# A change to a kernel

A Trainium2 kernel in raw Bass. Each change is traced through the code before it is run; then its result is given, and at the end why.

## The inputs

The reference program's inputs, by name, type and shape:

~~~text
x: float32 [2, 2048, 512]
ctx_1024: float32 [2, 77, 512]
g_xattn: float32 [1]
g_ffn: float32 [1]
L0_xattn_w_q: float32 [512, 512]
L0_xattn_w_k: float32 [512, 512]
L0_xattn_w_v: float32 [512, 512]
L0_xattn_w_o: float32 [512, 512]
L0_ffn_W_fc: float32 [2048, 512]
L0_ffn_ln_w: float32 [2048]
L0_ffn_ln_b: float32 [2048]
L0_ffn_W_proj: float32 [512, 2048]
~~~

## The kernel

This version passes the check below. Parts that the changes do not touch are left out, as marked.

~~~python
import concourse.bass as bass
from concourse import mybir
from contextlib import ExitStack
P = 128
B, T, D = 2, 2048, 512
S = 77
NH, HD = 16, 32
HF = 2048
DB = D // P
HB = HF // P
NP = T // P
HS = NH * S
NJ = -(-HS // P)
HPB = P // HD
VW = HD + 1
NCHUNK = 16
CW = 2 * HF * D // P // NCHUNK
GT = 4
NG = 2 * NP // GT
LN_EPS = 1e-5
GAMMA_EPS = 1e-6
X_SCALE = 2.0 ** 11
W_SCALE = 2.0 ** 15
Q_SHIFT = 2.0 ** -20
P_SCALE = 2.0 ** 12
G_SCALE = 2.0 ** 6
QKV_ORDER = ((0, 0), (0, 1), (1, 0))
def heads_of(j):
    return P * j // S, min((P * j + P - 1) // S, NH - 1)
def rows_of(j):
    return min(P, HS - P * j)
def build(nc, x, ctx_t, wq_t, wk_t, wv_t, wo_t, w_ffn, lnw, lnb, gates, out):
    f32, f16, bf16 = mybir.dt.float32, mybir.dt.float16, mybir.dt.bfloat16
    ALU = mybir.AluOpType
    ACT = mybir.ActivationFunctionType
    AX = mybir.AxisListType
# ... lines 37 to 39 left out
    blocks = "(k p) n -> p k n"
    keep = ExitStack()
    with keep:
        def sb(stack, name, shape, dt=f32):
            return stack.enter_context(nc.sbuf_tensor(name, shape, dt))
        def bank(stack, name, n=1):
            return stack.enter_context(nc.psum_tensor(name, [P, n * 512], f32))
        def sem(name):
            return keep.enter_context(nc.semaphore(name))
# ... lines 49 to 68 left out
        NT = 2 * NP
# ... lines 70 to 76 left out
        aseq, ve_ready, rs_ready, xn_ready = (sem("a_" + n) for n in ("ln_seq", "ve_ready", "rs_ready", "xn_ready"))
# ... lines 78 to 81 left out
        def norm_x(i):
            for s in range(2):
                last = nc.vector.bn_stats(st[:, s, :], xs[:, ds(i, 1), s, :].rearrange("p a n -> p (a n)"))
            last.then_inc(aseq, 1)
            nc.vector.wait_ge(aseq, 2 * i + 1)
            nc.vector.memset(pad[:], 0.0)
            for s in range(2):
                last = nc.vector.bn_aggr(mv[:, s, :], st[:, s, :])
            last.then_inc(aseq, 1)
            nc.vector.wait_ge(aseq, 2 * i + 2)
            nc.vector.tensor_scalar(ve[:], mv[:, :, 1], LN_EPS, X_SCALE ** -2, ALU.add, ALU.mult).then_inc(ve_ready, 1)
        def scale_x(i):
            nc.vector.wait_ge(rs_ready, i + 1)
            for s in range(2):
                nc.vector.tensor_scalar(xn[:, s, :], xs[:, ds(i, 1), s, :].rearrange("p a n -> p (a n)"),
                                        mv[:, s, 0:1], rs[:, s:s + 1], ALU.subtract, ALU.mult).then_inc(xn_ready, 1)
        def norm_group(g):
            for tt in range(GT):
# ... lines 100 to 108 left out
        def scale_group(g):
            nc.vector.wait_ge(g_rs_ready, g + 1)
            for tt in range(GT):
                nc.vector.tensor_scalar(g_xn[:, tt, :], xs_tiles[:, ds(GT * g + tt, 1), :].rearrange("p a n -> p (a n)"),
                                        g_mv[:, tt, 0:1], g_rs[:, tt:tt + 1], ALU.subtract, ALU.mult).then_inc(g_xn_ready, 1)
        wsc = sb(keep, "wsc", [P, HB])
        parts = sb(keep, "parts", [P, HB, 6], bf16)
# ... lines 116 to 118 left out
        with att:
# ... lines 120 to 127 left out
            psum = att.enter_context(nc.psum_tensor("psum", [P, 8 * 512], f32))
# ... lines 129 to 132 left out
            def transpose_x(i, s, to):
                nc.tensor.wait_ge(xn_ready, 2 * i + s + 1)
                for k in range(DB):
                    last = nc.tensor.transpose(to[:, k * P:(k + 1) * P], xn[:, s, k * P:(k + 1) * P], ident[:])
                last.then_inc(xt_prod, 1)
            def project_q(i, half, to, blocks=(0, 1)):
                nc.tensor.wait_ge(xt_ready, 2 * i + 2)
                for t in (2 * half + k for k in blocks):
                    for n, (a, b) in enumerate(QKV_ORDER):
                        for k in range(DB):
                            last = nc.tensor.matmul(to[:, (t % 2) * 2 * P:(t % 2 + 1) * 2 * P],
                                                    wq[:, a, k, t * P:(t + 1) * P], xt[:, b, k, :],
                                                    start=(n == 0 and k == 0), stop=(n == 2 and k == DB - 1))
                if 1 in blocks:
                    last.then_inc(q_prod, 1)
            def scores(i, s):
                nc.tensor.wait_ge(q_ready, 2 * i + 2)
                for t in range(DB):
                    c0, c1 = t * HPB * S, (t + 1) * HPB * S
                    cut = [c0] + [c for c in (512, 1024) if c0 < c < c1] + [c1]
                    for lo, hi in zip(cut, cut[1:]):
                        for n, (a, b) in enumerate(QKV_ORDER):
                            last = nc.tensor.matmul(sc_ps[:, lo:hi], q[:, a, t, s * P:(s + 1) * P], kd[:, b, s, lo:hi],
                                                    start=(n == 0), stop=(n == 2))
                last.then_inc(sc_prod, 1)
            def x_high(i, s, bank_):
                nc.scalar.wait_ge(xt_prod, 2 * i + s + 1)
                nc.scalar.copy(xt[:, 0, :, s * P:(s + 1) * P],
                               bank_[:, :].rearrange("p (k n) -> p k n", k=DB)).then_inc(xt_hi, 1)
            def x_low(i, s, bank_):
                nc.vector.wait_ge(xt_hi, 2 * i + s + 1)
                nc.vector.tensor_tensor(xt[:, 1, :, s * P:(s + 1) * P], bank_[:, :].rearrange("p (k n) -> p k n", k=DB),
                                        xt[:, 0, :, s * P:(s + 1) * P], ALU.subtract).then_inc(xt_ready, 1)
            def q_high(i, half, bank_):
                nc.scalar.wait_ge(q_prod, 2 * i + half + 1)
                nc.scalar.mul(q[:, 0, 2 * half:2 * half + 2, :],
                              bank_[:, :].rearrange("p (t n) -> p t n", t=2), Q_SHIFT).then_inc(q_hi, 1)
            def q_low(i, half, bank_):
                nc.vector.wait_ge(q_hi, 2 * i + half + 1)
                nc.vector.scalar_tensor_tensor(q[:, 1, 2 * half:2 * half + 2, :].rearrange("p t n -> p (t n)"),
                                               bank_[:, :], Q_SHIFT,
                                               q[:, 0, 2 * half:2 * half + 2, :].rearrange("p t n -> p (t n)"),
                                               ALU.mult, ALU.subtract).then_inc(q_ready, 1)
            tmp = ExitStack()
            with tmp:
                wraw = wt[:].rearrange("p k n -> p (k n)").bitcast(f32).rearrange("p (w k n) -> p w k n", w=4, k=DB)
                wq_r, wo_r, wk_r, wv_r = (wraw[:, n] for n in range(4))
                cx = sb(tmp, "cx", [P, DB, 2 * S])
                vs = sb(tmp, "vs", [P, 2, 2, NH, VW], f16)
                spread = sb(tmp, "spread", [P, 3, NJ * P], f16)
                gate = sb(tmp, "gate", [P, 2])
                mx = sb(tmp, "mx", [P, 8])
                sc = sb(tmp, "sc", [P, 8])
                guard = sb(tmp, "guard", [P, 8])
                prod = sb(tmp, "prod", [P, 4])
                KS = 256
                k_ps = psum[:, 0:DB * KS].rearrange("p (t n) -> p t n", t=DB)[:, :, 0:2 * S]
                v_ps = psum[0:S, 1024:2048].rearrange("p (b n) -> p b n", b=2)
                ROW_BANKS = (T0, T1, X0, V0)
                X0_BANKS, Q0_BANKS, X1_BANKS = (T0, T1), (X0, V0), (psum[:, 0:512], psum[:, 512:1024])
                NJH = NJ // 2
                s_wq, s_wo, s_wk, s_wv, s_cx, s_small, s_x0 = (sem(n) for n in (
                    "wq_loaded", "wo_loaded", "wk_loaded", "wv_loaded", "ctx_loaded", "small_loaded", "x0_loaded"))
                (ident_made, spread_zero, spread_made, kd_zero, vs_zero, vs_ones, max_q, max_o, max_k, max_v, big_q, big_o, big_k,
                 big_v, k_prod, v_prod, rows_prod, rows_read_a, rows_read_v, qseq, oseq, kseq, vseq, pseq, sc_q, sc_o, sc_k, sc_v,
                 mx_zero, wq_hi, wq_split, wo_scaled, wo_hi, kd_hi, kd_lo, vs_hi, vs_lo, th_done) = (sem("s_" + n) for n in (
                    "ident_made", "spread_zeroed", "spread_made", "kd_zeroed", "vs_zeroed", "vs_ones", "max_wq", "max_wo", "max_k",
                    "max_v", "big_wq", "big_wo", "big_k", "big_v", "k_product", "v_product", "rows_product", "rows_read_act",
                    "rows_read_dve", "wq_seq", "wo_seq", "k_seq", "v_seq", "scales_seq", "wq_scale", "wo_scale", "k_scale",
                    "v_scale", "mx_zeroed", "wq_hi", "wq_split", "wo_scaled", "wo_hi", "kd_hi", "kd_lo", "vs_hi", "vs_lo",
                    "tanh_made"))
                def kd_grid(part, h):
                    return kd[HD * h:HD * (h + 1), part].rearrange("p b (t q s) -> p b t q s", t=DB, q=HPB)[:, :, :, h, :]
                def k_rows(h):
                    return k_ps[HD * h:HD * (h + 1)].rearrange("p t (b s) -> p b t s", b=2)
                ROWS = [(part, b, half) for part in range(2) for b in range(2) for half in range(2)]
                with nc.Block() as block:
                    @block.sync
                    def _(sp):
                        sp.dma_start(cx[:], ctx_t.rearrange(blocks, p=P)).then_inc(s_cx, 16)
                        sp.dma_start(wq_r, wq_t.rearrange(blocks, p=P)).then_inc(s_wq, 16)
                        sp.dma_start(xs[:, 0], x_v[:, 0]).then_inc(s_x0, 16)
                        sp.dma_start(wk_r, wk_t.rearrange(blocks, p=P)).then_inc(s_wk, 16)
                        sp.dma_start(wo_r, wo_t.rearrange(blocks, p=P)).then_inc(s_wo, 16)
                        sp.dma_start(lnw_s[:], lnw).then_inc(s_small, 16)
                        sp.dma_start(lnb_s[:], lnb).then_inc(s_small, 16)
                        sp.dma_start(gate[:], gates).then_inc(s_small, 16)
                        sp.dma_start(wv_r, wv_t.rearrange(blocks, p=P)).then_inc(s_wv, 16)
                        sp.dma_start(xs[:, 1], x_v[:, 1]).then_inc(s_x1, 16)
                        sp.dma_start(xs[:, 2], x_v[:, 2]).then_inc(x_in, 16)
                    @block.gpsimd
                    def _(pool):
                        g = nc.gpsimd
                        g.memset(ident[:], 0.0)
                        g.memset(ones[:], 1.0)
                        g.memset(neg_half[:], -0.5)
                        g.memset(vs[:], 0.0).then_inc(vs_zero, 1)
                        pool.wait_ge(vs_zero, 1)
                        g.affine_select(out=ident[:], in_=ident[:], compare_op=ALU.not_equal, fill=1.0, base=0,
                                        pattern=[[-1, P]], channel_multiplier=1).then_inc(ident_made, 1)
                        g.memset(vs[:, 0, :, :, HD:VW], W_SCALE).then_inc(vs_ones, 1)
                        for part in range(2):
                            g.memset(kd[:, part].bitcast(f32), 0.0).then_inc(kd_zero, 1)
                        def rstd(i):
                            pool.wait_ge(ve_ready, i + 1)
                            g.tensor_tensor(rs[:], ve[:], neg_half[:, 0:2], ALU.pow).then_inc(rs_ready, 1)
                        def all_max(c0, c1):
                            return g.partition_all_reduce(big[:, c0:c1], mx[:, c0:c1], P, bass.bass_isa.ReduceOp.absmax)
                        pool.wait_ge(max_q, 1)
                        all_max(0, 1).then_inc(big_q, 1)
                        rstd(0)
                        pool.wait_ge(max_o, 2)
                        all_max(1, 3).then_inc(big_o, 1)
                        pool.wait_ge(max_k, 1)
                        all_max(3, 4).then_inc(big_k, 1)
                        rstd(1)
                        pool.wait_ge(max_v, 1)
                        all_max(4, 5).then_inc(big_v, 1)
                        pool.wait_ge(wo_hi, 1)
                        g.tensor_tensor(wo[:, 1].rearrange("p k n -> p (k n)"), wo_r.rearrange("p k n -> p (k n)"),
                                        wo[:, 0].rearrange("p k n -> p (k n)"), ALU.subtract)
                        rstd(2)
                    @block.tensor
                    def _(pe):
                        mm = nc.tensor.matmul
                        pe.wait_ge(s_cx, 16)
                        pe.wait_ge(s_wk, 16)
                        for t in range(DB):
                            for k in range(DB):
                                last = mm(k_ps[:, t, :], wk_r[:, k, t * P:(t + 1) * P], cx[:, k, :],
                                          start=(k == 0), stop=(k == DB - 1))
                        last.then_inc(k_prod, 1)
                        pe.wait_ge(ident_made, 1)
                        transpose_x(0, 0, X0_BANKS[0])
                        transpose_x(0, 1, X0_BANKS[1])
                        pe.wait_ge(s_wv, 16)
                        for b in range(2):
                            for k in range(DB):
                                last = mm(v_ps[:, b, :], cx[:, k, b * S:(b + 1) * S], wv_r[:, k, :],
                                          start=(k == 0), stop=(k == DB - 1))
                        last.then_inc(v_prod, 1)
                        pe.wait_ge(wq_split, 1)
                        project_q(0, 0, Q0_BANKS[0])
                        project_q(0, 1, Q0_BANKS[1])
                        pe.wait_ge(kd_lo, HPB)
                        transpose_x(1, 0, X1_BANKS[0])
                        transpose_x(1, 1, X1_BANKS[1])
                        pe.wait_ge(spread_made, 1)
                        pe.wait_ge(q_ready, 2)
                        for n, (part, b, half) in enumerate(ROWS):
                            pe.wait_ge(*((vs_hi, 1) if part == 0 else (vs_lo, 1)))
                            if n >= 4:
                                pe.wait_ge((rows_read_a, rows_read_v)[half], n // 2 - 1)
                            for j in range(NJH * half, NJH * (half + 1)):
                                for slot in range(3):
                                    h = min(heads_of(j)[0] + slot, NH - 1)
                                    last = mm(ROW_BANKS[n % 4][:, (3 * (j - NJH * half) + slot) * VW:][:, 0:VW],
                                              spread[0:S, slot, P * j:P * (j + 1)], vs[0:S, part, b, h, :], start=True, stop=True)
                            last.then_inc(rows_prod, 1)
                        pe.wait_ge(xt_ready, 4)
                        scores(0, 0)
                    @block.scalar
                    def _(act):
                        a = nc.scalar
                        act.wait_ge(sc_q, 1)
                        a.activation(wq[:, 0], wq_r, ACT.Copy, scale=sc[:, 0:1]).then_inc(wq_hi, 1)
                        x_high(0, 0, X0_BANKS[0])
                        x_high(0, 1, X0_BANKS[1])
                        act.wait_ge(sc_k, 1)
                        act.wait_ge(kd_zero, 2)
                        for h in range(HPB):
                            a.activation(kd_grid(0, h), k_rows(h), ACT.Copy,
                                         scale=sc[HD * h:HD * (h + 1), 3:4]).then_inc(kd_hi, 1)
                        act.wait_ge(s_small, 48)
                        a.activation(th[:], gate[:], ACT.Tanh).then_inc(th_done, 1)
                        act.wait_ge(sc_o, 1)
                        a.activation(wo_r, wo_r, ACT.Copy, scale=sc[:, 1:2]).then_inc(wo_scaled, 1)
                        act.wait_ge(wo_scaled, 1)
                        a.copy(wo[:, 0], wo_r).then_inc(wo_hi, 1)
                        act.wait_ge(sc_v, 1)
                        act.wait_ge(vs_ones, 1)
                        a.activation(vs[0:S, 0, :, :, 0:HD], v_ps.rearrange("p b (h c) -> p b h c", c=HD), ACT.Copy,
                                     scale=sc[0:S, 4:5]).then_inc(vs_hi, 1)
                        q_high(0, 0, Q0_BANKS[0])
                        q_high(0, 1, Q0_BANKS[1])
                        x_high(1, 0, X1_BANKS[0])
                        x_high(1, 1, X1_BANKS[1])
                        for n, (part, b, half) in enumerate(ROWS):
                            if half == 0:
                                act.wait_ge(rows_prod, n + 1)
                                a.copy(vd[:, part, b, 0:NJH].rearrange("p j c -> p (j c)"),
                                       ROW_BANKS[n % 4][:, 0:NJH * 3 * VW]).then_inc(rows_read_a, 1)
                    @block.vector
                    def _(dve):
                        v = nc.vector
                        def scale_of(c0, c1, seq):
                            v.tensor_scalar(guard[:, c0:c1], big[:, c0:c1], 1e-30, None, ALU.max).then_inc(seq, 1)
                            dve.wait_ge(seq, 1)
                            v.reciprocal(inv[:, c0:c1], guard[:, c0:c1]).then_inc(seq, 1)
                            dve.wait_ge(seq, 2)
                            return v.tensor_scalar(sc[:, c0:c1], inv[:, c0:c1], W_SCALE, None, ALU.mult)
                        def w_low(w, raw, scale):
                            return v.scalar_tensor_tensor(w[:, 1].rearrange("p k n -> p (k n)"), raw.rearrange("p k n -> p (k n)"),
                                                          scale, w[:, 0].rearrange("p k n -> p (k n)"), ALU.mult, ALU.subtract)
                        def kd_low(h):
                            dve.wait_ge(kd_hi, h + 1)
                            for b in range(2):
                                last = v.scalar_tensor_tensor(kd_grid(1, h)[:, b], k_rows(h)[:, b], sc[HD * h:HD * (h + 1), 3:4],
                                                              kd_grid(0, h)[:, b], ALU.mult, ALU.subtract)
                            last.then_inc(kd_lo, 1)
                        def max_of(c, values):
                            return v.tensor_reduce(mx[0:values.shape[0], c:c + 1], values, AX.XY, ALU.max, apply_absolute_value=True)
                        v.memset(mx[:], 0.0).then_inc(mx_zero, 1)
                        v.memset(spread[:].bitcast(f32), 0.0).then_inc(spread_zero, 1)
                        dve.wait_ge(ident_made, 1)
                        dve.wait_ge(spread_zero, 1)
                        for j in range(NJ):
                            for slot in range(3):
                                r = S * (heads_of(j)[0] + slot) - P * j
                                r0, r1 = max(r, 0), min(r + S, P, HS - P * j)
                                if r1 > r0:
                                    last = v.tensor_copy(spread[:, slot, P * j + r0:P * j + r1], ident[:, r0 - r:r1 - r])
                        last.then_inc(spread_made, 1)
                        dve.wait_ge(mx_zero, 1)
                        dve.wait_ge(s_wq, 16)
                        max_of(0, wq_r).then_inc(max_q, 1)
                        dve.wait_ge(s_x0, 16)
                        norm_x(0)
                        dve.wait_ge(big_q, 1)
                        scale_of(0, 1, qseq).then_inc(sc_q, 1)
                        scale_x(0)
                        dve.wait_ge(wq_hi, 1)
                        w_low(wq, wq_r, sc[:, 0:1]).then_inc(wq_split, 1)
                        dve.wait_ge(s_wo, 16)
                        max_of(1, wo_r).then_inc(max_o, 1)
                        dve.wait_ge(s_small, 48)
                        v.tensor_reduce(mx[:, 2:3], lnw_s[:], AX.X, ALU.max, apply_absolute_value=True).then_inc(max_o, 1)
                        dve.wait_ge(k_prod, 1)
                        max_of(3, k_ps).then_inc(max_k, 1)
                        dve.wait_ge(big_k, 1)
                        scale_of(3, 4, kseq).then_inc(sc_k, 1)
                        x_low(0, 0, X0_BANKS[0])
                        x_low(0, 1, X0_BANKS[1])
                        dve.wait_ge(s_x1, 16)
                        norm_x(1)
                        dve.wait_ge(big_o, 1)
                        scale_of(1, 3, oseq).then_inc(sc_o, 1)
                        kd_low(0)
                        kd_low(1)
                        dve.wait_ge(v_prod, 1)
                        max_of(4, v_ps).then_inc(max_v, 1)
                        kd_low(2)
                        kd_low(3)
                        scale_x(1)
                        dve.wait_ge(big_v, 1)
                        scale_of(4, 5, vseq).then_inc(sc_v, 1)
                        dve.wait_ge(vs_hi, 1)
                        for b in range(2):
                            last = v.scalar_tensor_tensor(vs[0:S, 1, b, :, 0:HD], v_ps[:, b, :].rearrange("p (h c) -> p h c", c=HD),
                                                          sc[0:S, 4:5], vs[0:S, 0, b, :, 0:HD], ALU.mult, ALU.subtract)
                        last.then_inc(vs_lo, 1)
                        q_low(0, 0, Q0_BANKS[0])
                        q_low(0, 1, Q0_BANKS[1])
                        x_low(1, 0, X1_BANKS[0])
                        x_low(1, 1, X1_BANKS[1])
                        for n, (part, b, half) in enumerate(ROWS):
                            if n == 5:
                                dve.wait_ge(x_in, 16)
                                norm_x(2)
                            if half == 1:
                                dve.wait_ge(rows_prod, n + 1)
                                v.tensor_copy(vd[:, part, b, NJH:NJ].rearrange("p j c -> p (j c)"),
                                              ROW_BANKS[n % 4][:, 0:NJH * 3 * VW]).then_inc(rows_read_v, 1)
                        scale_x(2)
                        dve.wait_ge(th_done, 1)
                        v.tensor_tensor(prod[:, 0:1], big[:, 0:1], big[:, 3:4], ALU.mult)
                        v.tensor_tensor(prod[:, 1:2], big[:, 1:2], big[:, 4:5], ALU.mult).then_inc(pseq, 1)
# ... lines 410 to 413 left out
            with run:
# ... lines 415 to 424 left out
                PW = 4
# ... lines 426 to 428 left out
                PT_BANKS = ((T0, T1, X0), (T1, X0, V0))
                PT_BLOCKS = ((0, 4), (4, 8), (8, NJ))
                PV_BANKS = ((V1, T0), (X0, V0))
                PV_BOTH = [psum[:, 512 * n:512 * (n + 2)].rearrange("p (a c) -> p a c", a=2)[:, :, 0:8 * VW].rearrange(
                    "p a (h c) -> p a h c", h=8) for n in (3, 6)]
                OT_BANKS = (T0, X0)
                O_BANKS = (T0, V0)
# ... lines 436 to 442 left out
                with nc.Block() as block:
                    @block.sync
                    def _(sp):
                        def load_x(i):
                            sp.dma_start(xs[:, ds(i, 1)], x_v[:, ds(i, 1)]).then_inc(x_in, 16)
                        def load_sum(c):
                            if c >= 2:
                                sp.wait_ge(abs_done, c - 1)
                            sp.dma_start(wf[:, c % 2], w_ffn[2 * c:2 * c + 2].rearrange("c p n -> p c n")).then_inc(wf_in[c % 2], 16)
                        def load_chunk(c, k):
                            sp.dma_start(wc[k][:], w_ffn[ds(c, 1)].rearrange("c p n -> p (c n)")).then_inc(w_in[k], 16)
                        load_x(3)
                        load_sum(0)
                        load_sum(1)
                        load_chunk(0, 0)
                        load_chunk(1, 1)
                        for c in range(2, 2 * PW):
                            sp.wait_ge(x_in, 16 * c)
                            load_x(c + 2)
                            load_sum(c)
                        with sp.Fori(2 * PW + 2, NP) as i:
                            sp.wait_ge(x_in, 16 * i - 32)
                            load_x(i)
                        with sp.Fori(0, NCHUNK // 2 - 1) as m:
                            for k in range(2):
                                sp.wait_ge(w_done, 2 * m + k + 1)
                                load_chunk(2 * m + k + 2, k)
                    @block.gpsimd
                    def _(pool):
                        g = nc.gpsimd
                        def carry_wait():
                            g.tensor_tensor(pool_pad[:], neg_half[:, 0:1], neg_half[:, 1:2], ALU.mult)
                        def rstd(i):
                            pool.wait_ge(ve_ready, i + 1)
                            g.tensor_tensor(rs[:], ve[:], neg_half[:, 0:2], ALU.pow).then_inc(rs_ready, 1)
                        def ternarize(m, k):
                            i = 2 * m + k
                            pool.wait_ge(w_in[k], 16 * m + 16)
                            carry_wait()
                            g.tensor_copy(tc[:], thr_c[:, ds(i, 1), :].rearrange("p a b -> p (a b)")).then_inc(t_cur, 1)
                            pool.wait_ge(t_cur, i + 1)
                            carry_wait()
                            g.tensor_scalar(wa[:], wc[k][:], tc[:, 0:1], None, ALU.is_gt)
                            g.tensor_scalar(wb[:], wc[k][:], tc[:, 1:2], None, ALU.is_lt).then_inc(w_cmp, 1)
                            pool.wait_ge(w_cmp, i + 1)
                            g.tensor_tensor(wt[:, ds(i, 1), :].rearrange("p a n -> p (a n)"), wa[:], wb[:],
                                            ALU.subtract).then_inc(w_done, 1)
                        for i in range(PW):
                            rstd(i + 3)
                        pool.wait_ge(thr_made, 1)
                        with pool.Fori(0, NCHUNK // 2) as m:
                            rstd(m + PW + 3)
                            ternarize(m, 0)
                            ternarize(m, 1)
                        for i in range(NCHUNK // 2 + PW + 3, NP):
                            rstd(i)
                        for k in range(2):
                            pool.wait_ge(g_ve_ready, k + 1)
                            g.tensor_tensor(g_rs[:], g_ve[:], neg_half[:, 0:GT], ALU.pow).then_inc(g_rs_ready, 1)
                    @block.tensor
# ... lines 503 to 530 left out
                        def transpose_o(i, s):
                            pe.wait_ge(normed, 2 * i + s + 1)
                            for k in range(DB):
                                last = nc.tensor.transpose(OT_BANKS[s][:, k * P:(k + 1) * P], o[:, s, k * P:(k + 1) * P], ident[:])
                            last.then_inc(ot_prod, 1)
                        def project_o(i, s):
                            pe.wait_ge(ot_ready, 2 * i + s + 1)
                            for n, (a, b) in enumerate(QKV_ORDER):
                                for k in range(DB):
                                    last = mm(O_BANKS[s][:, :], ot[:, s, a, k, :], wo[:, b, k, :],
                                              start=(n == 0 and k == 0), stop=(n == 2 and k == DB - 1))
                            last.then_inc(o_prod, 1)
                        def transpose_group(tt, to):
                            pe.wait_ge(g_xn_ready, tt + 1)
                            for k in range(DB):
                                last = nc.tensor.transpose(to[:, k * P:(k + 1) * P], g_xn[:, tt, k * P:(k + 1) * P], ident[:])
                            last.then_inc(g_xt_prod, 1)
# ... lines 548 to 603 left out
                    @block.scalar
                    def _(act):
                        a = nc.scalar
                        def exp(i, s):
                            act.wait_ge(shifted, 2 * i + s + 1)
                            a.activation(pr[:, s, 0:HS], pr[:, s, 0:HS], ACT.Exp, scale=esc[:]).then_inc(expd, 1)
                        def p_high(i, s):
                            for c, (j0, j1) in enumerate(PT_BLOCKS):
                                act.wait_ge(pt_prod, 3 * (2 * i + s) + c + 1)
                                a.mul(pt[:, s, 0, P * j0:P * j1], PT_BANKS[s][c][:, 0:P * (j1 - j0)], P_SCALE).then_inc(pt_hi, 1)
                        def o_high(i, s):
                            act.wait_ge(ot_prod, 2 * i + s + 1)
                            a.mul(ot[:, s, 0].rearrange("p k n -> p (k n)"), OT_BANKS[s][:, :], W_SCALE).then_inc(ot_hi, 1)
                        def group_high(tt, bank_):
                            act.wait_ge(g_xt_prod, tt + 1)
                            a.copy(g_xt[:, 0, :, tt * P:(tt + 1) * P], bank_.rearrange("p (k n) -> p k n", k=DB)).then_inc(g_xt_hi, 1)
                        def abs_sum(i, k):
                            act.wait_ge(wf_in[k], 16 * i + 16)
                            a.activation(wf[:, k], wf[:, k], ACT.Abs,
                                         accum_out=asum[:, 2 * i + k:2 * i + k + 1]).then_inc(abs_done, 1)
                        def one_pair(i, q_ahead=True, x_ahead=True, sums=False):
                            if not q_ahead:
                                group_high(0, V1)
                            exp(i, 0)
                            if sums:
                                abs_sum(i, 0)
                            if q_ahead:
                                q_high(i + 1, 0, V1)
                            p_high(i, 0)
                            if not q_ahead:
                                group_high(1, V0)
                            exp(i, 1)
                            if q_ahead:
                                q_high(i + 1, 1, V0)
                            p_high(i, 1)
                            o_high(i, 0)
                            if x_ahead:
                                x_high(i + 2, 0, V1)
                                x_high(i + 2, 1, T1)
                            if not q_ahead:
                                group_high(2, V1)
                                group_high(3, T1)
                            if sums:
                                abs_sum(i, 1)
                            o_high(i, 1)
                        for i in range(PW):
                            one_pair(i, sums=True)
                        with act.Fori(PW, NP - 2) as i:
                            one_pair(i)
                        one_pair(NP - 2, x_ahead=False)
                        one_pair(NP - 1, q_ahead=False, x_ahead=False)
                    @block.vector
                    def _(dve):
                        v = nc.vector
                        def shift_scores(i, s):
                            dve.wait_ge(sc_prod, 2 * i + s + 1)
                            grid = sc_ps[:, 0:HS].rearrange("p (h k) -> p h k", h=NH)
                            v.tensor_reduce(mxs[:, s, :], grid, AX.X, ALU.max).then_inc(maxd, 1)
                            dve.wait_ge(maxd, 2 * i + s + 1)
                            v.tensor_tensor(pr[:, s, 0:HS].rearrange("p (h k) -> p h k", h=NH), grid,
                                            mxs[:, s, :].unsqueeze(2).broadcast_to([P, NH, S]), ALU.subtract).then_inc(shifted, 1)
                        def p_low(i, s):
                            for c, (j0, j1) in enumerate(PT_BLOCKS):
                                dve.wait_ge(pt_hi, 3 * (2 * i + s) + c + 1)
                                v.scalar_tensor_tensor(pt[:, s, 1, P * j0:P * j1], PT_BANKS[s][c][:, 0:P * (j1 - j0)], P_SCALE,
                                                       pt[:, s, 0, P * j0:P * j1], ALU.mult, ALU.subtract).then_inc(pt_ready, 1)
                        def norm_o(i, s):
                            dve.wait_ge(pv_prod, 2 * i + s + 1)
                            sums, values = PV_BOTH[s][:, :, :, HD], PV_BOTH[s][:, :, :, 0:HD]
                            v.reciprocal(rc[:, s, :].rearrange("p (a h) -> p a h", a=2), sums).then_inc(rcp, 1)
                            dve.wait_ge(rcp, 2 * i + s + 1)
                            v.tensor_tensor(o[:, s, :].rearrange("p (a h c) -> p a h c", a=2, h=8), values,
                                            rc[:, s, :].rearrange("p (a h) -> p a h", a=2).unsqueeze(3).broadcast_to([P, 2, 8, HD]),
                                            ALU.mult).then_inc(normed, 1)
                        def o_low(i, s):
                            dve.wait_ge(ot_hi, 2 * i + s + 1)
                            v.scalar_tensor_tensor(ot[:, s, 1].rearrange("p k n -> p (k n)"), OT_BANKS[s][:, :], W_SCALE,
                                                   ot[:, s, 0].rearrange("p k n -> p (k n)"),
                                                   ALU.mult, ALU.subtract).then_inc(ot_ready, 1)
                        def add_branch(i, s):
                            dve.wait_ge(o_prod, 2 * i + s + 1)
                            tile = xs[:, ds(i, 1), s, :].rearrange("p a n -> p (a n)")
                            v.scalar_tensor_tensor(tile, O_BANKS[s][:, :], osc[:], tile, ALU.mult, ALU.add).then_inc(x_done, 1)
                        def group_low(tt, bank_):
                            dve.wait_ge(g_xt_hi, tt + 1)
                            v.tensor_tensor(g_xt[:, 1, :, tt * P:(tt + 1) * P], bank_.rearrange("p (k n) -> p k n", k=DB),
                                            g_xt[:, 0, :, tt * P:(tt + 1) * P], ALU.subtract).then_inc(g_xt_ready, 1)
                        def thresholds():
                            dve.wait_ge(g_prod, 1)
# ... lines 693 to 702 left out
                        def weight_pieces():
# ... lines 704 to 708 left out
                            v.tensor_tensor(rest[:, 0, :], wsc[:], parts[:, :, 0], ALU.subtract)
                            v.tensor_tensor(rest[:, 1, :], lnb_s[:], parts[:, :, 3], ALU.subtract).then_inc(fseq, 1)
                            dve.wait_ge(fseq, 3)
                            v.tensor_copy(parts[:, :, 1], rest[:, 0, :])
                            v.tensor_copy(parts[:, :, 4], rest[:, 1, :]).then_inc(fseq, 1)
                            dve.wait_ge(fseq, 4)
                            v.tensor_tensor(parts[:, :, 2], rest[:, 0, :], parts[:, :, 1], ALU.subtract)
                            v.tensor_tensor(parts[:, :, 5], rest[:, 1, :], parts[:, :, 4], ALU.subtract).then_inc(pieces, 1)
                        def one_pair(i, first=False, q_ahead=True, x_ahead=True, norm_ahead=True, gammas=False):
                            if gammas:
# ... lines 719 to 771 left out
        with ffn:
            GR = 8
# ... lines 774 to 791 left out
            Z = [bank(ffn, f"Z{k}") for k in range(4)]
            R = [bank(ffn, f"R{k}") for k in range(2)]
            XB = bank(ffn, "XB")
            SB = bank(ffn, "SB")
            XT_BANKS = (XB, XB, SB, XB)
# ... lines 797 to 804 left out
            with nc.Block() as block:
                @block.sync
                def _(sp):
                    with sp.Fori(0, NG) as g:
                        for tt in range(GT):
                            sp.wait_ge(ob_ready, GT * g + tt + 1)
                            sp.dma_start(out_v[:, ds(2 * g + tt // 2, 1), tt % 2, :],
                                         ob[:, tt % 2:tt % 2 + 1, :]).then_inc(stored[tt % 2], 16)
                    for k in range(2):
                        sp.wait_ge(stored[k], 16 * NT // 2)
                @block.gpsimd
                def _(pool):
                    g_ = nc.gpsimd
                    g_.memset(zero[:], 0.0)
                    g_.memset(pick[:], 1.0).then_inc(picked, 1)
                    pool.wait_ge(picked, 1)
                    g_.affine_select(out=pick[:, 0, :], in_=pick[:, 0, :], compare_op=ALU.is_ge, fill=0.0, base=2,
                                     pattern=[[0, P]], channel_multiplier=-1)
                    g_.affine_select(out=pick[:, 1, :], in_=pick[:, 1, :], compare_op=ALU.is_ge, fill=0.0, base=-3,
                                     pattern=[[0, P]], channel_multiplier=1).then_inc(picked, 1)
                    def rstd(g):
                        pool.wait_ge(g_ve_ready, g + 1)
                        g_.tensor_tensor(g_rs[:], g_ve[:], neg_half[:, 0:GT], ALU.pow).then_inc(g_rs_ready, 1)
                    def group(g, norm_ahead=True):
                        for h in range(HB):
                            pool.wait_ge(sq_done, HB * g + h + 1)
                            if h == 0:
                                g_.tensor_tensor(s12[:, 1], sq[:, 0], zero[:], ALU.add).then_inc(s2_done, 1)
                            else:
                                pool.wait_ge(s2_done, HB * g + h)
                                g_.tensor_tensor(s12[:, 1], s12[:, 1], sq[:, h % 4], ALU.add).then_inc(s2_done, 1)
                        pool.wait_ge(ge_ready, g + 1)
                        g_.tensor_tensor(grs[:], ge[:], neg_half[:, 0:GT], ALU.pow).then_inc(grs_ready, 1)
                        pool.wait_ge(c_done, 1)
                        pool.wait_ge(g_xn_ready, GT * g + GT)
                        for tt in range(GT):
                            tile = xs_tiles[:, ds(GT * g + tt, 1), :].rearrange("p a n -> p (a n)")
                            g_.tensor_tensor(tile, tile, cb[:], ALU.add).then_inc(x_biased, 1)
                        if norm_ahead:
                            rstd(g + 2)
                    with pool.Fori(0, NG - 2) as g:
                        group(g)
                    group(NG - 2, norm_ahead=False)
                    group(NG - 1, norm_ahead=False)
# ... lines 849 to 851 left out
                    def transpose_x(g, tt, to):
                        pe.wait_ge(g_xn_ready, GT * g + tt + 1)
                        for k in range(DB):
                            last = nc.tensor.transpose(to[:, k * P:(k + 1) * P], g_xn[:, tt, k * P:(k + 1) * P], ident[:])
                        last.then_inc(g_xt_prod, 1)
                    def up(g, h, first):
                        if not (first and h < 4):
                            pe.wait_ge(gelu_done, HB * g + h - 3)
                        for k in range(DB):
                            for a in range(2):
                                last = mm(Z[h % 4][:, :], wfc[:, k, h * P:(h + 1) * P], g_xt[:, a, k, :],
                                          start=(k == 0 and a == 0), stop=(k == DB - 1 and a == 1))
                        last.then_inc(z_prod, 1)
# ... lines 865 to 874 left out
                    def turn_sums(g, k):
                        for tt in range(GT):
                            last = nc.tensor.transpose((SB, XB)[k][:, tt * P:(tt + 1) * P], s12[:, k, tt * P:(tt + 1) * P], ident[:])
                        last.then_inc(st_prod, 1)
                    def column_sums():
                        pe.wait_ge(pieces, 1)
                        for h in range(HB):
                            last = mm(R[0][0:6, :], parts[:, h, :], wpr[:, h, :], start=(h == 0), stop=(h == HB - 1))
                        last.then_inc(c6, 1)
                    def spread_sums():
                        pe.wait_ge(c6_out, 1)
                        pe.wait_ge(picked, 2)
                        mm(R[1][:, :], pick[:, 0, :], colsum[:], start=True, stop=True)
                        mm(SB[:, :], pick[:, 1, :], colsum[:], start=True, stop=True).then_inc(cwb, 1)
# ... lines 889 to 921 left out
                @block.scalar
                def _(act):
                    a_ = nc.scalar
                    def x_high(g, tt, bank_):
                        act.wait_ge(g_xt_prod, GT * g + tt + 1)
                        a_.copy(g_xt[:, 0, :, tt * P:(tt + 1) * P], bank_[:, :].rearrange("p (k n) -> p k n", k=DB)).then_inc(g_xt_hi, 1)
                    def square(g, h, first):
                        act.wait_ge(gelu_done, HB * g + h + 1)
                        if not (first and h < 4):
                            act.wait_ge(s2_done, HB * g + h - 3)
                        a_.activation(sq[:, h % 4], gf[:, h % GR], ACT.Square).then_inc(sq_done, 1)
                    def gelu(g, h, first):
                        act.wait_ge(z_prod, HB * g + h + 1)
                        if not (first and h < GR):
                            act.wait_ge(s1_done, HB * g + h - GR + 1)
                        a_.activation(gf[:, h % GR], Z[h % 4][:, :], ACT.Gelu, scale=1.0 / X_SCALE).then_inc(gelu_done, 1)
                    def group(g, first=False, final=False):
                        for h in range(HB):
                            gelu(g, h, first)
                            if h:
                                square(g, h - 1, first)
                        square(g, HB - 1, first)
                        if not final:
                            for tt in range(GT):
                                x_high(g + 1, tt, XT_BANKS[tt])
                    group(0, first=True)
                    with act.Fori(1, NG - 1) as g:
                        group(g)
                    group(NG - 1, final=True)
                @block.vector
                def _(dve):
                    v = nc.vector
                    def x_low(g, tt, bank_):
                        dve.wait_ge(g_xt_hi, GT * g + tt + 1)
                        v.tensor_tensor(g_xt[:, 1, :, tt * P:(tt + 1) * P], bank_[:, :].rearrange("p (k n) -> p k n", k=DB),
                                        g_xt[:, 0, :, tt * P:(tt + 1) * P], ALU.subtract).then_inc(g_xt_ready, 1)
# ... lines 958 to 1027 left out
def kernel(**inputs):
# ... lines 1029 to 1031 left out
    def a(name):
        return np.asarray(inputs[name])
    def turned(name):
        return np.ascontiguousarray(a(name).T)
# ... lines 1036 to 1048 left out
    args = [nc.dram_tensor(n, v.shape, mybir.dt.from_np(v.dtype), kind="ExternalInput").ap() for n, v in arrays.items()]
    out = nc.dram_tensor("out", (B, T, D), mybir.dt.float32, kind="ExternalOutput").ap()
# ... lines 1051 to 1054 left out
~~~

## The check

Each version is built for the chip and then run in the instruction-level simulator with its race detector on. The run must end, and the outputs must be finite and agree with the reference within bounds. A version can fail by a data race, a semaphore race, a deadlock, NaN or inf, wrong values, a read of memory that it has not written, or a refusal by the build. The simulator fills memory that was never written with NaN and refuses most reads of bytes that still belong to an earlier tile.

## Change 1, to the kernel above

~~~diff
--- before.py
+++ after.py
@@ -180,6 +180,7 @@
                 cx = sb(tmp, "cx", [P, DB, 2 * S])
                 vs = sb(tmp, "vs", [P, 2, 2, NH, VW], f16)
                 spread = sb(tmp, "spread", [P, 3, NJ * P], f16)
+                ks = sb(tmp, "ks", [P, DB, 2 * S])
                 gate = sb(tmp, "gate", [P, 2])
                 mx = sb(tmp, "mx", [P, 8])
                 sc = sb(tmp, "sc", [P, 8])
@@ -195,29 +196,29 @@
                     "wq_loaded", "wo_loaded", "wk_loaded", "wv_loaded", "ctx_loaded", "small_loaded", "x0_loaded"))
                 (ident_made, spread_zero, spread_made, kd_zero, vs_zero, vs_ones, max_q, max_o, max_k, max_v, big_q, big_o, big_k,
                  big_v, k_prod, v_prod, rows_prod, rows_read_a, rows_read_v, qseq, oseq, kseq, vseq, pseq, sc_q, sc_o, sc_k, sc_v,
-                 mx_zero, wq_hi, wq_split, wo_scaled, wo_hi, kd_hi, kd_lo, vs_hi, vs_lo, th_done) = (sem("s_" + n) for n in (
+                 mx_zero, wq_hi, wq_split, wo_scaled, wo_hi, k_scaled, kd_hi, kd_lo, vs_hi, vs_lo, th_done) = (sem("s_" + n) for n in (
                     "ident_made", "spread_zeroed", "spread_made", "kd_zeroed", "vs_zeroed", "vs_ones", "max_wq", "max_wo", "max_k",
                     "max_v", "big_wq", "big_wo", "big_k", "big_v", "k_product", "v_product", "rows_product", "rows_read_act",
                     "rows_read_dve", "wq_seq", "wo_seq", "k_seq", "v_seq", "scales_seq", "wq_scale", "wo_scale", "k_scale",
-                    "v_scale", "mx_zeroed", "wq_hi", "wq_split", "wo_scaled", "wo_hi", "kd_hi", "kd_lo", "vs_hi", "vs_lo",
+                    "v_scale", "mx_zeroed", "wq_hi", "wq_split", "wo_scaled", "wo_hi", "k_scaled", "kd_hi", "kd_lo", "vs_hi", "vs_lo",
                     "tanh_made"))
                 def kd_grid(part, h):
                     return kd[HD * h:HD * (h + 1), part].rearrange("p b (t q s) -> p b t q s", t=DB, q=HPB)[:, :, :, h, :]
                 def k_rows(h):
-                    return k_ps[HD * h:HD * (h + 1)].rearrange("p t (b s) -> p b t s", b=2)
+                    return ks[HD * h:HD * (h + 1)].rearrange("p t (b s) -> p b t s", b=2)
                 ROWS = [(part, b, half) for part in range(2) for b in range(2) for half in range(2)]
                 with nc.Block() as block:
                     @block.sync
                     def _(sp):
                         sp.dma_start(cx[:], ctx_t.rearrange(blocks, p=P)).then_inc(s_cx, 16)
+                        sp.dma_start(wk_r, wk_t.rearrange(blocks, p=P)).then_inc(s_wk, 16)
                         sp.dma_start(wq_r, wq_t.rearrange(blocks, p=P)).then_inc(s_wq, 16)
                         sp.dma_start(xs[:, 0], x_v[:, 0]).then_inc(s_x0, 16)
-                        sp.dma_start(wk_r, wk_t.rearrange(blocks, p=P)).then_inc(s_wk, 16)
+                        sp.dma_start(wv_r, wv_t.rearrange(blocks, p=P)).then_inc(s_wv, 16)
                         sp.dma_start(wo_r, wo_t.rearrange(blocks, p=P)).then_inc(s_wo, 16)
                         sp.dma_start(lnw_s[:], lnw).then_inc(s_small, 16)
                         sp.dma_start(lnb_s[:], lnb).then_inc(s_small, 16)
                         sp.dma_start(gate[:], gates).then_inc(s_small, 16)
-                        sp.dma_start(wv_r, wv_t.rearrange(blocks, p=P)).then_inc(s_wv, 16)
                         sp.dma_start(xs[:, 1], x_v[:, 1]).then_inc(s_x1, 16)
                         sp.dma_start(xs[:, 2], x_v[:, 2]).then_inc(x_in, 16)
                     @block.gpsimd
@@ -241,13 +242,26 @@
                         pool.wait_ge(max_q, 1)
                         all_max(0, 1).then_inc(big_q, 1)
                         rstd(0)
+                        def kd_low(h):
+                            pool.wait_ge(kd_hi, h + 1)
+                            if h:
+                                pool.wait_ge(kd_lo, h)
+                            for b in range(2):
+                                last = g.tensor_tensor(kd_grid(1, h)[:, b], k_rows(h)[:, b], kd_grid(0, h)[:, b], ALU.subtract)
+                            last.then_inc(kd_lo, 1)
+                        pool.wait_ge(max_k, 1)
+                        all_max(3, 4).then_inc(big_k, 1)
+                        kd_low(0)
+                        kd_low(1)
+                        pool.wait_ge(kd_lo, 2)
                         pool.wait_ge(max_o, 2)
                         all_max(1, 3).then_inc(big_o, 1)
-                        pool.wait_ge(max_k, 1)
-                        all_max(3, 4).then_inc(big_k, 1)
-                        rstd(1)
                         pool.wait_ge(max_v, 1)
                         all_max(4, 5).then_inc(big_v, 1)
+                        rstd(1)
+                        kd_low(2)
+                        kd_low(3)
+                        pool.wait_ge(kd_lo, 4)
                         pool.wait_ge(wo_hi, 1)
                         g.tensor_tensor(wo[:, 1].rearrange("p k n -> p (k n)"), wo_r.rearrange("p k n -> p (k n)"),
                                         wo[:, 0].rearrange("p k n -> p (k n)"), ALU.subtract)
@@ -274,7 +288,7 @@
                         pe.wait_ge(wq_split, 1)
                         project_q(0, 0, Q0_BANKS[0])
                         project_q(0, 1, Q0_BANKS[1])
-                        pe.wait_ge(kd_lo, HPB)
+                        pe.wait_ge(k_scaled, 1)
                         transpose_x(1, 0, X1_BANKS[0])
                         transpose_x(1, 1, X1_BANKS[1])
                         pe.wait_ge(spread_made, 1)
@@ -289,6 +303,7 @@
                                     last = mm(ROW_BANKS[n % 4][:, (3 * (j - NJH * half) + slot) * VW:][:, 0:VW],
                                               spread[0:S, slot, P * j:P * (j + 1)], vs[0:S, part, b, h, :], start=True, stop=True)
                             last.then_inc(rows_prod, 1)
+                        pe.wait_ge(kd_lo, HPB)
                         pe.wait_ge(xt_ready, 4)
                         scores(0, 0)
                     @block.scalar
@@ -299,10 +314,11 @@
                         x_high(0, 0, X0_BANKS[0])
                         x_high(0, 1, X0_BANKS[1])
                         act.wait_ge(sc_k, 1)
+                        a.activation(ks[:], k_ps, ACT.Copy, scale=sc[:, 3:4]).then_inc(k_scaled, 1)
+                        act.wait_ge(k_scaled, 1)
                         act.wait_ge(kd_zero, 2)
                         for h in range(HPB):
-                            a.activation(kd_grid(0, h), k_rows(h), ACT.Copy,
-                                         scale=sc[HD * h:HD * (h + 1), 3:4]).then_inc(kd_hi, 1)
+                            a.copy(kd_grid(0, h), k_rows(h)).then_inc(kd_hi, 1)
                         act.wait_ge(s_small, 48)
                         a.activation(th[:], gate[:], ACT.Tanh).then_inc(th_done, 1)
                         act.wait_ge(sc_o, 1)
@@ -334,12 +350,6 @@
                         def w_low(w, raw, scale):
                             return v.scalar_tensor_tensor(w[:, 1].rearrange("p k n -> p (k n)"), raw.rearrange("p k n -> p (k n)"),
                                                           scale, w[:, 0].rearrange("p k n -> p (k n)"), ALU.mult, ALU.subtract)
-                        def kd_low(h):
-                            dve.wait_ge(kd_hi, h + 1)
-                            for b in range(2):
-                                last = v.scalar_tensor_tensor(kd_grid(1, h)[:, b], k_rows(h)[:, b], sc[HD * h:HD * (h + 1), 3:4],
-                                                              kd_grid(0, h)[:, b], ALU.mult, ALU.subtract)
-                            last.then_inc(kd_lo, 1)
                         def max_of(c, values):
                             return v.tensor_reduce(mx[0:values.shape[0], c:c + 1], values, AX.XY, ALU.max, apply_absolute_value=True)
                         v.memset(mx[:], 0.0).then_inc(mx_zero, 1)
@@ -361,31 +371,27 @@
                         dve.wait_ge(big_q, 1)
                         scale_of(0, 1, qseq).then_inc(sc_q, 1)
                         scale_x(0)
+                        dve.wait_ge(k_prod, 1)
+                        max_of(3, k_ps).then_inc(max_k, 1)
+                        dve.wait_ge(big_k, 1)
+                        scale_of(3, 4, kseq).then_inc(sc_k, 1)
                         dve.wait_ge(wq_hi, 1)
                         w_low(wq, wq_r, sc[:, 0:1]).then_inc(wq_split, 1)
+                        x_low(0, 0, X0_BANKS[0])
+                        x_low(0, 1, X0_BANKS[1])
                         dve.wait_ge(s_wo, 16)
                         max_of(1, wo_r).then_inc(max_o, 1)
                         dve.wait_ge(s_small, 48)
                         v.tensor_reduce(mx[:, 2:3], lnw_s[:], AX.X, ALU.max, apply_absolute_value=True).then_inc(max_o, 1)
-                        dve.wait_ge(k_prod, 1)
-                        max_of(3, k_ps).then_inc(max_k, 1)
-                        dve.wait_ge(big_k, 1)
-                        scale_of(3, 4, kseq).then_inc(sc_k, 1)
-                        x_low(0, 0, X0_BANKS[0])
-                        x_low(0, 1, X0_BANKS[1])
+                        dve.wait_ge(v_prod, 1)
+                        max_of(4, v_ps).then_inc(max_v, 1)
+                        dve.wait_ge(big_o, 1)
+                        scale_of(1, 3, oseq).then_inc(sc_o, 1)
                         dve.wait_ge(s_x1, 16)
                         norm_x(1)
-                        dve.wait_ge(big_o, 1)
-                        scale_of(1, 3, oseq).then_inc(sc_o, 1)
-                        kd_low(0)
-                        kd_low(1)
-                        dve.wait_ge(v_prod, 1)
-                        max_of(4, v_ps).then_inc(max_v, 1)
-                        kd_low(2)
-                        kd_low(3)
-                        scale_x(1)
                         dve.wait_ge(big_v, 1)
                         scale_of(4, 5, vseq).then_inc(sc_v, 1)
+                        scale_x(1)
                         dve.wait_ge(vs_hi, 1)
                         for b in range(2):
                             last = v.scalar_tensor_tensor(vs[0:S, 1, b, :, 0:HD], v_ps[:, b, :].rearrange("p (h c) -> p h c", c=HD),
~~~

### Trace

1. Hunks in order.
- H1: new fp32 SBUF tensor `ks` [128, 4, 154].
- H2: new semaphore `k_scaled`; `k_rows` reads `ks` instead of `k_ps`; loads of `wk_r`, `wv_r` issued earlier.
- H3: `kd_low` on GpSimd (reads `ks`, `kd` part 0; writes `kd` part 1; `kd_hi`, `kd_lo`); `all_max` and `rstd(1)` reordered.
- H4: PE waits `k_scaled` 1 before writing `X1_BANKS` (banks 0, 1).
- H5: PE waits `kd_lo` 4 before `scores(0, 0)`.
- H6: ACT writes `ks` from `k_ps`, then copies `ks` into `kd` part 0.
- H7: DVE `kd_low` removed, with its `kd_hi` waits.
- H8: DVE stream reordered (k scale, `x_low(0, *)`, `max_of(4)`, `norm_x(1)`, `scale_x(1)`).

2. Names, space, legality. `k_scaled` sits after `wo_hi` in both the tuple and the strings. `ks` is 4·154·4 = 2464 bytes per partition; the total cannot be formed, since the declarations of `kd`, `xs` and `wt`, among others, are left out. The Trainium skill, "PSUM — Partial Sum Buffer", bars GpSimd from PSUM; its `kd_low` takes `ks` and `kd`, both SBUF. All three operands start at partition 32h. After `[:, b]` each is [32, 4, 77]. The DMAs keep their own semaphores, and `s_small` still totals 48.

3. Who writes `ks` first? `a.activation(ks[:], k_ps, ...)` covers all 128×4×154 elements; `k_ps` is fully written by the 16 matmuls. It follows `act.wait_ge(sc_k, 1)`, behind `big_k`, `max_k`, `k_prod`, so DVE's `max_of(3, k_ps)` has completed and the banks are free. ACT's copies follow `act.wait_ge(k_scaled, 1)`. GpSimd reads after `kd_hi` ≥ h+1, which implies `k_scaled` and `kd_zero` 2, so its own memset of part 1 is complete. Values: hi = round(ks), lo = ks − hi, the same split as before, with `sc[:, 3:4]` read on all partitions, written by `scale_of(3, 4)`.

4. Deadlock walk.
- DVE `max_q` 1; GpSimd `big_q` 1; DVE `norm_x(0)` gives `ve_ready` 1; `rstd(0)`; `sc_q` 1; `scale_x(0)` gives `xn_ready` 2.
- PE `k_prod` 1; DVE `max_k`; GpSimd `big_k`; DVE `sc_k`. ACT `wq_hi`, `xt_hi` 2, `k_scaled`, `kd_hi` 1..4.
- GpSimd `kd_low(0)`, `kd_low(1)`: `kd_lo` 2. DVE `wq_split`, `xt_ready` 2, `max_o` 2, `v_prod` (PE needs only `s_wv`), `max_v`.
- GpSimd `big_o`, `big_v`, then `rstd(1)` needs `ve_ready` 2: DVE passes `big_o`, `sc_o`, `norm_x(1)`. `big_v` is already raised; `scale_x(1)` gets `rs_ready` 2.
- GpSimd `kd_lo` 3, 4; `wo_hi` comes from ACT after `sc_o`; `rstd(2)` follows `norm_x(2)` at n = 5, which depends on nothing later on GpSimd. `kd_lo` 4 reaches PE.
No cycle appears. `kd_lo` has one incrementer, chained by `wait_ge(kd_lo, h)`, counts 1..4 against `HPB` = 4.

5. Banks 0 and 1. `k_ps` spans columns 0..1023, the same as `X1_BANKS`. Its readers are now `max_of(3)` and the `ks` activation; `pe.wait_ge(k_scaled, 1)` covers both before `transpose_x(1, 0)`. `v_ps` (banks 2, 3): `max_of(4)` precedes ACT's read via `sc_v`, and DVE's second read waits `vs_hi`. `scores(0, 0)` follows `xt_ready` 4 and `kd_lo` 4, so `kd` is complete.

6. What did the removed `dve.wait_ge(kd_hi, h + 1)` also order? ACT's `kd_hi` follows `x_high(0, *)`, hence `xt_prod` 2, hence PE's read of `xn`. Does `scale_x(1)` overwrite `xn` early? `x_low(0, 1)` waits `xt_hi` 2, which implies `xt_prod` 2, and precedes `scale_x(1)` on DVE. That wait protects `xn`.

7. `rs` and `ve`. `rstd(1)` writes `rs`, which `scale_x(0)` reads. It waits `ve_ready` 2, from `norm_x(1)`. DVE passes no `xn_ready` wait directly, but `xt_hi` 1, 2 ← `xt_prod` ← `pe.wait_ge(xn_ready, ...)` shows both `scale_x(0)` instructions complete before `norm_x(1)` rewrites `mv` and `ve`. `ve` was read by `rstd(0)`, covered by `rs_ready` 1. For `norm_x(2)`, `x_low(1, *)` gives the same chain.

8. `mx` and `big`, by column. GpSimd `all_max(3, 4)` reads `mx[:, 3]` and writes `big[:, 3]`; DVE writes `mx[:, 1]`, `mx[:, 2]`, `mx[:, 4]` only after `dve.wait_ge(big_k, 1)`, and in other columns. `scale_of(1, 3)` reads `big[:, 1:3]` while `all_max(4, 5)` may write `big[:, 4]`: disjoint bytes. Each `scale_of` has its own sequence semaphore and columns of `guard`, `inv`, `sc`. `w_low` reads `sc[:, 0:1]` after `wq_hi`, which implies `sc_q`. `max_of(4, v_ps)` writes 77 partitions, the rest zero from `mx_zero`.

9. GpSimd neighbours. The Trainium skill, "GPSIMD Engine Reference", warns that consecutive Pool instructions are no barrier between cores.
- `kd_low(h)`, b = 0 and 1: they write disjoint halves and read only ACT's output.
- `all_max(3, 4)` then `kd_low(0)`: `kd_hi` 1 implies `sc_k`, thus `big_k`, so it has completed.
- `kd_low(1)` then `all_max(1, 3)`: `pool.wait_ge(kd_lo, 2)`.
- `all_max(1, 3)` then `all_max(4, 5)`: the one wait between is `max_v` 1. `max_of(4)` now precedes `dve.wait_ge(big_o, 1)`, so `max_v` does not imply `big_o`. Are named bytes shared? Reads are `mx[:, 1:3]` and `mx[:, 4]`, writes `big[:, 1:3]` and `big[:, 4]`; the columns do not overlap. Whether `partition_all_reduce` uses hidden scratch, the Trainium skill does not say.
- `rstd(1)` then `kd_low(2)`: `rs` against `kd`, no shared byte. `kd_low(2)` reads partitions 64..95 after `kd_hi` 3.
- The `wo[:, 1]` subtract follows `wo_hi` and `kd_lo` 4.

10. ACT/GpSimd overlap on `kd`. ACT writes part 0 of head h+1 (partitions 32(h+1)..) while GpSimd reads part 0 and writes part 1 on partitions 32h..32h+31; partitions differ. Both read `ks`, never written again.

11. `xt` and `wo_r`. `x_high(1, 0)` rewrites `xt` after `q_high(0, 1)` waited `q_prod` 2, so `project_q(0, *)` has finished reading. `max_of(1, wo_r)` precedes the in-place scale via `max_o`, `big_o`, `sc_o`. `project_q` into X0/V0 waits `xt_ready` 2. `ROWS` still wait `q_ready` 2 and `vs_hi`.

12. Weighing. No certain fault is found: every moved read has a writer and a wait, and the semaphore walk ends. The open points are SBUF room for 2464 more bytes and the adjacent `all_max` pair, neither decided against the change by printed lines. The riskiest new access is GpSimd's read of `ks` and `kd_grid(0, h)`, closed by `pool.wait_ge(kd_hi, h + 1)`; the reuse of banks 0 and 1 is closed by `pe.wait_ge(k_scaled, 1)`. The version is expected to pass.

Verdict before the run: it passes the check (chance of passing: 80 in 100).

### Result

The version failed with a data race.

~~~text
RaceCondition: Serialization hazard (Pool instruction with Q7 core 4 reading SBUF partitions 64-79 then Pool instruction with Q7 core 0 reading SBUF partitions 64-79): the earlier instruction is Pool instruction #29 and engine Pool is only synchronized with Pool instructions through #26 when the current instruction issues; two Q7 cores both reading, or both writing, the same 16 SBUF partitions at the same time can corrupt data and hang the Pool engine (seen on trn2 hardware). Make the Pool engine wait for the earlier instruction's completion before it issues the current one.
Earlier instruction:
I-95 :  PL TensorTensor wait:S[a_ve_ready]>=2 out=[dt.float32@rs_set:[[2, 128], [1, 2]]] in=[dt.float32@ve_set:[[2, 128], [1, 2]], dt.float32@neg_half_set:[[8, 128], [1, 2]]] op=AluOpType.pow  update:S[a_rs_ready]++1
Current instruction:
I-98 :  PL TensorTensor wait:S[s_kd_lo]>=2 out=[dt.float16@kd_set+318010:[[4928, 32], [308, 4], [1, 77]]] in=[dt.float32@ks_set+39424:[[616, 32], [154, 4], [1, 77]], dt.float16@kd_set+315546:[[4928, 32], [308, 4], [1, 77]]] op=AluOpType.subtract 
~~~

## Trying a fix

The earlier instruction, I-95 (#29), is `rstd(1)`: its operands start at partition 0, so core 4 reads 64-79. The current one, I-98, is the b = 0 subtract of `kd_low(2)`: it starts at partition 64, so core 0 reads 64-79. Step 9 looked only for shared bytes, but this hazard concerns shared partitions. `kd_low(2)` waits for `kd_hi` 3 and `kd_lo` 2; both can be reached before `rstd(1)` ends, and `kd_lo` 2 comes from `kd_low(1)`, before both later `all_max` calls. Placing `rstd(1)` directly before `kd_low(2)` set it off. With the calls in this order, a repair must make Pool wait for `rstd(1)`, whose own `rs_ready` reaches 2; that point also follows the two `all_max` calls. The other changes of start partition have waits: `kd_lo` between heads and before partition-0 work, and `kd_hi` before `kd_low(0)`.

~~~diff
--- before.py
+++ after.py
@@ -260,4 +260,5 @@
                         all_max(4, 5).then_inc(big_v, 1)
                         rstd(1)
+                        pool.wait_ge(rs_ready, 2)
                         kd_low(2)
                         kd_low(3)
~~~

`rstd(0)` and `rstd(1)` are the only increments of `rs_ready` before the new wait, so 2 means that `rstd(1)` has completed on every core. `rstd(1)` depends on `norm_x(1)`, whose DVE path needs nothing from `kd_low(2)`, so no cycle arises. The increment by `rstd(2)` comes later on Pool and cannot disturb the count. No space is added. The remaining risk is a fault later in the run that this one hid; the printed waits show none. Chance of passing: 88 in 100.

The patched version passed the check.

The run confirms that `pool.wait_ge(rs_ready, 2)` removes the reported hazard and that no second fault was hidden behind it; the patched version was not run on a chip. It cures the fault with a real order and gives up only the overlap of `rstd(1)`, and of any part of `all_max(4, 5)` still running, with the start of `kd_low(2)`. The place of `rstd(1)` is not the whole cause: the message has Pool synchronized only through #26; `ve_ready` 2, which follows `big_o`, covers `all_max(1, 3)`, but no wait covered `all_max(4, 5)` before `rstd(1)` (#29) either. Without `rstd(1)` there, `kd_low(2)` would still have had no wait for `all_max(4, 5)`. The cause lists `kd_low(0)` among "other changes of start partition", but it starts at partition 0, as `all_max(3, 4)` does.

## Why change 1 failed

The rule comes from the message: two Q7 cores must not both read, or both write, the same 16 SBUF partitions at once, whatever the bytes. In the original kernel `rstd(1)` needed no such wait: `kd_low` ran on VectorE, and the printed Pool instructions around `rstd(1)` span all 128 partitions. The message reports corruption and hangs on trn2; the failing version was not run on a chip.

The trace in hindsight. Step 9 visited the pair and closed it: "`rstd(1)` then `kd_low(2)`: `rs` against `kd`, no shared byte." It never asked which cores serve a 32-partition operand starting at 64.

The printed change hinted at the rule. `pool.wait_ge(kd_lo, h)`, `pool.wait_ge(kd_lo, 2)` and `pool.wait_ge(kd_lo, 4)` guard no shared data; each stands at a switch of the Pool partition range. At h = 2 the wait of `kd_low` asks for `kd_lo` 2, which Pool has already waited for before the two `all_max` calls, so it orders nothing that follows them. Two heads share no partition, so this rule alone asks for no wait between one head and the next. Steps 4 and 9 mentioned such waits without asking their purpose. The switch from `rstd(1)` (0..127) to `kd_low(2)` (64..95) is the one switch with no wait implying completion.

Step 12 called the `ks` read closed by `kd_hi`, which orders it against ACT's copies and not against `rstd(1)`. The open `all_max(1, 3)`, `all_max(4, 5)` pair stays adjacent in the patched version, so the check does not object to it.

To carry over. Count the Q7 cores from the start partition of each operand. Where two GpSimd instructions with different start partitions both read, or both write, the same 16 partitions through different cores, check that a wait implies the earlier one's completion, even where no byte is shared and even where the two are not adjacent. Existing same-engine waits that guard no data may mark such places; look for the switch that lacks one.
